# A change to a kernel

A Trainium2 kernel in raw Bass for eight cores. Each change is traced through the code before it is run; then its result is given, and at the end why.

## The inputs

From the reference program:

~~~python
kernel_name = 'mk_recurrent_d1_jaxref_1024_c9a68d'
def setup_inputs(seed: int = 0):
    np.random.seed(seed)
    _w = jnp.asarray
    def _L0_attn_setup():
        import jax, jax.numpy as jnp
        import numpy as np
        B, L, E, H, G, W, D = (2, 4096, 1024, 16, 2, 256, 64)
        def _rope(q, k, sin, cos):
            qe, qo = (q[..., ::2], q[..., 1::2])
            ke, ko = (k[..., ::2], k[..., 1::2])
            q_rot = jnp.concatenate([qe * cos - qo * sin, qe * sin + qo * cos], axis=-1)
            k_rot = jnp.concatenate([ke * cos - ko * sin, ke * sin + ko * cos], axis=-1)
            return (q_rot, k_rot)
        key = jax.random.key(seed)
        ks = jax.random.split(key, 8)
        kv_dim = E // (H // G)
        s = 0.02
        return {'x': jax.random.normal(ks[0], (B, L, E), jnp.float32), 'Wq1': jax.random.normal(ks[1], (E, E), jnp.float32) * s, 'Wq2': jax.random.normal(ks[2], (E, E), jnp.float32) * s, 'Wk1': jax.random.normal(ks[3], (E, kv_dim), jnp.float32) * s, 'Wk2': jax.random.normal(ks[4], (E, kv_dim), jnp.float32) * s, 'Wv': jax.random.normal(ks[5], (E, kv_dim), jnp.float32) * s, 'Wout': jax.random.normal(ks[6], (E, E), jnp.float32) * s, 'bout': jnp.zeros((E,), jnp.float32), 'lq1': jnp.full((D,), 0.1, jnp.float32), 'lk1': jnp.full((D,), 0.1, jnp.float32), 'lq2': jnp.full((D,), -0.1, jnp.float32), 'lk2': jnp.full((D,), -0.1, jnp.float32)}
    _L0_attn_in = _L0_attn_setup()
    def _L0_ffn_setup():
        import jax, jax.numpy as jnp
        import numpy as np
        DIM = 1024
        HIDDEN = 3072
        SCALE = 1.0 / 127.0
        def _dequant(w_int, dtype):
            return w_int.astype(dtype) * jnp.asarray(SCALE, dtype)
        key = jax.random.key(seed)
        k_x, k_g, k_u, k_d = jax.random.split(key, 4)
        x = jax.random.normal(k_x, (4, 2048, DIM), dtype=jnp.float32)
        w_gate = jax.random.randint(k_g, (HIDDEN, DIM), -127, 128, dtype=jnp.int32)
        w_up = jax.random.randint(k_u, (HIDDEN, DIM), -127, 128, dtype=jnp.int32)
        w_down = jax.random.randint(k_d, (DIM, HIDDEN), -127, 128, dtype=jnp.int32)
        return {'x': x, 'w_gate': w_gate, 'w_up': w_up, 'w_down': w_down}
    _L0_ffn_in = _L0_ffn_setup()
    _d = {
        "L0_attn_x": _L0_attn_in["x"],
        "L0_attn_Wq1": _L0_attn_in["Wq1"],
        "L0_attn_Wq2": _L0_attn_in["Wq2"],
        "L0_attn_Wk1": _L0_attn_in["Wk1"],
        "L0_attn_Wk2": _L0_attn_in["Wk2"],
        "L0_attn_Wv": _L0_attn_in["Wv"],
        "L0_attn_Wout": _L0_attn_in["Wout"],
        "L0_attn_bout": _L0_attn_in["bout"],
        "L0_attn_lq1": _L0_attn_in["lq1"],
        "L0_attn_lk1": _L0_attn_in["lk1"],
        "L0_attn_lq2": _L0_attn_in["lq2"],
        "L0_attn_lk2": _L0_attn_in["lk2"],
        "L0_ffn_w_gate": _L0_ffn_in["w_gate"],
        "L0_ffn_w_up": _L0_ffn_in["w_up"],
        "L0_ffn_w_down": _L0_ffn_in["w_down"],
    }
    _x0 = _d["L0_attn_x"]
    _d["L0_attn_x"] = jax.random.normal(jax.random.fold_in(jax.random.key(seed), 1), (2, 16384, 1024), dtype=_x0.dtype)
    del _x0
    return _d
~~~

## The kernel

This version passes the check below. Parts that the changes do not touch are left out, as marked.

~~~python
import numpy as np
from contextlib import ExitStack
import concourse.bass as bass
import concourse.mybir as mybir
from concourse.bass_utils import run_bass_kernel_spmd
F32 = mybir.dt.float32
BF16 = mybir.dt.bfloat16
I32 = mybir.dt.int32
AF = mybir.ActivationFunctionType
ALU = mybir.AluOpType
AX = mybir.AxisListType
B, L, E, H, G, W, D = 2, 16384, 1024, 16, 2, 256, 64
HID = 3072
NCORE = 8
QPC = 4096
NW = 16
AW = 2176
ACH = AW // 128
EPS = 1e-5
HALF127 = 0.5 / 127.0
CY = 0.25 / 127.0 ** 3
BLK = [(0, 512), (512, 512), (1024, 512), (1536, 512), (2048, 128)]
XSLOT = [0, 1, 2, 0, 1]
PBS = ([(0, j) for j in range(6)] + [(1, j) for j in range(6)]
# ... lines 25 to 27 left out
NPB = len(PBS)
PB_OF = {bj: i for i, bj in enumerate(PBS)}
V_AFTER = {14: 0, 17: 1, 26: 2, 35: 3, 37: 4}
T_BEFORE = {2: 4, 3: 5, 4: 6, 5: 7, 10: 8, 12: 9, 14: 10, 16: 11, 19: 12, 21: 13, 23: 14, 25: 15, 26: 16,
            28: 17, 30: 18, 32: 19, 34: 20, 36: 21, 38: 22, 40: 23, 42: 24}
T_OF = {ch: i for i, ch in T_BEFORE.items()}
ST_AFTER = {0: 5, 1: 6, 2: 7}
ST_AFTER.update({T_OF[ch] - 4: ch for ch in range(8, 25)})
TAB_AT = {3: 2, 16: 3, 19: 4}
CAST_AT = {34: 0, 37: 1, 40: 2, 43: 3}
WDC_AT = {12: 0, 17: 1, 22: 2, 27: 3, 32: 4}
WDC_BEAT = {40: 5, 52: 6, 64: 7}
WO_BEAT = 24
Q_AT = {22 + 2 * n: divmod(n, 4) for n in range(8)}
# ... lines 42 to 44 left out
    for ch in range(4):
# ... lines 46 to 55 left out
AUX, NAUX = _aux_numbers()
def _store_counts():
    tot, out = [0, 0, 0, 0], []
    for i, (b, j) in enumerate(PBS):
        tot[i % 4] += 16 * (8 if j == 8 else 1)
        out.append(tot[i % 4])
    return out, tot
EO_AFTER, EO_ALL = _store_counts()
def _x_slots():
    seen, slots, nth = [0, 0, 0, 0], [], []
    for ch in range(17 + 32):
        s = ch % 4 if ch < NP1 else (ch - NP1) % 2
        seen[s] += 1
        slots.append(s)
        nth.append(seen[s])
    return slots, nth
XS, XN = _x_slots()
BEATS = []
for _g in range(4):
    for _m in range(24):
        for _h in range(2):
            BEATS += [("G", _g, _m, _h), ("U", _g, _m, _h)]
    for _h in range(2):
        for _i in range(8):
            _m = _i if _h == 0 else 7 - _i
            BEATS += [("D0", _g, _m, _h), ("D1", _g, _m, _h), ("D2", _g, _m, _h), ("O", _g, _m, _h)]
NB = len(BEATS)
NU = 256
NQD = NU // 4
RL, RA, RT = 3, 6, 7
LV = lambda q: {14: 13, 15: 11, 31: 13}.get(q, 16)
def ub(u):
    if u < 64:
        return (15 * u) // 8
    return 121 + (49 * (u - u % 2 - 64)) // 20 + 2 * (u % 2)
U_AT = {}
for _u in range(NU):
    U_AT.setdefault(ub(_u), []).append(_u)
SCORES_AT = {}
for _u in range(NU):
    SCORES_AT.setdefault(ub(_u - 1) if _u >= 64 and _u % 2 else ub(_u), []).append(_u)
V_AT = {}
for _q in range(NQD):
    _b = ub(4 * _q + 3) + LV(_q)
    V_AT.setdefault(next((x for x in (_b, _b - 1, _b - 2) if x in SCORES_AT), _b), []).append(_q)
def _tenants():
    ffn, ring, by_beat, by_quad = 0, [], {}, {}
    for b in range(NB + 20):
        for q in V_AT.get(b, []):
            by_quad[q] = len(ring)
            ring.append(("a", q + 1))
        if b < NB and BEATS[b][0] in ("G", "U", "D0", "O"):
            by_beat[b] = (len(ring), ffn)
            ring.append(("d", ffn + 1))
            ffn += 1
    return ring, by_beat, by_quad, ffn
RING, RB, RQ, NFF = _tenants()
TH_OF, _n = {}, 0
# ... lines 114 to 117 left out
TH_B = sorted(TH_OF)
O_B = [b for b in range(NB) if BEATS[b][0] == "O"]
O_OF = {b: i for i, b in enumerate(O_B)}
GB = lambda i: 160 * (i // 24) + 4 * (i % 24)
CASTS = lambda i: i < 48
STORED = lambda i: 24 <= i < 48
def _gate_up_loads():
    slots = [(0, 1, 2, 5, 3, 4)[i % 6] if i < 18 else i % 3 for i in range(96)]
    nth = [sum(1 for j in range(i + 1) if slots[j] == s and CASTS(j) == CASTS(i)) for i, s in enumerate(slots)]
    prev = [max([j for j in range(i) if slots[j] == s], default=-1) for i, s in enumerate(slots)]
    return slots, nth, prev
WS, WN, WPREV = _gate_up_loads()
LATE_CAST = {}
# ... lines 131 to 134 left out
FFN_OF = lambda b: RB[b][1]
# ... lines 136 to 146 left out
        uses.append((s, sum(1 for x in loads if x[1] == s)))
    return loads, uses
WD_LOADS, WD_USES = _down_loads()
def _tables():
    inv = np.exp(np.arange(0, D, 2, dtype=np.float64) * (-np.log(10000.0) / D))
    freqs = np.concatenate([inv, inv, inv, inv])
    tabs = []
    for qq in range(4):
        ang = freqs[:, None] * (2048 * qq + np.arange(AW, dtype=np.float64))[None, :]
        s, c = np.sin(ang).astype(np.float32), np.cos(ang).astype(np.float32)
        tabs.append(np.ascontiguousarray(np.stack([s, c], axis=1)))
    return tabs
def build_nc():
    nc = bass.Bass("TRN2", target_bir_lowering=False, dynamic_dma_scratch_size=8192)
    ap = lambda name, shape, dt, kind: nc.dram_tensor(name, shape, dt, kind=kind).ap()
# ... lines 162 to 177 left out
    with ExitStack() as ctx:
        mksem = lambda n: ctx.enter_context(nc.semaphore(n))
        at = [(nc.sbuf_base + 31) // 32 * 32]
        def sb(name, shape, dt, over=None):
            size = int(np.prod(shape[1:])) * (2 if dt == BF16 else 4)
            off = at[0] if over is None else over
            if over is None:
                at[0] += (size + 31) // 32 * 32
            return nc.alloc_sbuf_tensor_at(name, shape, dt, offset=off)
        ident = sb("ident", [128, 128], BF16)
        zbias = sb("zbias", [128, 1], F32)
        ones1 = sb("ones1", [1, 128], F32)
        nhalf = sb("nhalf", [128, 1], F32)
        lamt = sb("lamt", [128, 8], F32)
        dots = sb("dots", [1, 130], F32)
        bo_sb = sb("bo_sb", [128, 16], F32)
        bnb = sb("bnb", [128, 2, 12], F32)
        mvb = sb("mvb", [128, 2, 2], F32)
        veps = sb("veps", [128, 2], F32)
        rstd = sb("rstd", [128, 49], F32)
        nmr = sb("nmr", [128, 49], F32)
        negm = sb("negm", [128, 4, 4], F32)
        zs = sb("zs", [128, 4, 4], F32)
        rz = sb("rz", [128, 4, 4], F32)
        o_h = at[0]
        h_sb = sb("h_sb", [128, 24, 1024], BF16)
        w_pair = [sb(f"w_pair{j}", [128, 8, 2, 128], BF16, over=o_h + 4096 * j) for j in range(9)]
        wv_sb = sb("wv_sb", [128, 8, 128], BF16, over=o_h + 4096 * 9)
        o_a = at[0]
        a_sb = [sb(f"a_sb{i}", [128, 8, 512], BF16) for i in range(3)]
        xna = [sb(f"xna{i}", [128, 8, 512], BF16, over=o_a + 8192 * i) for i in range(3)]
        xn_fm = sb("xn_fm", [128, 8, 1024], BF16)
# ... lines 210 to 214 left out
        wo_sb = sb("wo_sb", [128, 8, 8, 128], BF16)
        k_sb = sb("k_sb", [128, 2, AW], BF16)
        v_tm = sb("v_tm", [128, ACH, 128], BF16)
        q_sb = [sb(f"q_sb{i}", [128, 2, 8, 256], BF16) for i in range(2)]
        o_p = at[0]
        p_sb = [sb(f"p_sb{i}", [128, 2, 2, 256], BF16) for i in range(4)]
# ... lines 221 to 227 left out
        o_th = at[0]
        th = [sb(f"th{i}", [128, 512], F32) for i in range(2)]
        gg = [sb(f"gg{i}", [128, 512], F32) for i in range(2)]
        xrow += [sb(f"xrow{i + 2}", [128, E], F32, over=o_th + 4096 * i) for i in range(2)]
        hu = [sb(f"hu{i}", [128, 512], BF16) for i in range(2)]
        xr = [sb(f"xr{i}", [128, E], BF16) for i in range(2)]
        o_xt = at[0]
        xt = [sb(f"xt{i}", [128, 512], F32) for i in range(3)]
        lv_sb = sb("lv_sb", [1, 256], F32, over=o_xt)
        ps = [ctx.enter_context(nc.psum_tensor(f"ps{i}", [128, 2, 512], F32)) for i in range(4)]
        aux_bank = lambda n: ps[3][:, n % 2, :]
        ring_bank = lambda r: (ps[3], ps[3], ps[2], ps[2])[r % 4][:, r % 2, :]
        score_ps = lambda u: ps[u % 2][:].rearrange("p h (a k) -> p h a k", k=256)
        s_const = mksem("s_const")
        s_iden = mksem("s_iden")
        s_lv = mksem("s_lv")
        s_bo = mksem("s_bo")
        s_bs = mksem("s_bs")
        s_lm = mksem("s_lm")
        s_le = mksem("s_le")
        s_lc = mksem("s_lc")
        s_x = [mksem(f"s_x{i}") for i in range(4)]
# ... lines 250 to 271 left out
        s_wd = [mksem(f"s_wd{i}") for i in range(3)]
        s_xl = [mksem(f"s_xl{i}") for i in range(3)]
        s_so = [mksem(f"s_so{i}") for i in range(3)]
        s_ff = mksem("s_ff")
        s_th = mksem("s_th")
        s_dr = mksem("s_dr")
        s_ox = mksem("s_ox")
        s_s = mksem("s_s")
        s_mx = mksem("s_mx")
        s_p = mksem("s_p")
        s_rz = mksem("s_rz")
        s_pl = mksem("s_pl")
        s_A = mksem("s_A")
        s_T = [mksem(f"s_T{i}") for i in range(3)]
        s_av = mksem("s_av")
        s_ae = mksem("s_ae")
        rows_of = lambda ch: (x_attn[ch * 128:(ch + 1) * 128, :] if ch < ACH
                              else x_ffn[(ch - ACH) * 128:(ch - ACH + 1) * 128, :])
        unit = lambda u: (u // 16, (u // 8) % 2, u % 8)
        rows_beat = lambda ch: 160 * ((ch - NP1) // 8) + 90 + 7 * ((ch - NP1) % 8)
        ROWS_AT = {rows_beat(ch): ch for ch in range(NP1, 49)}
        def await_slot(e, i):
            if WPREV[i] >= 0:
                e.wait_ge(s_ff, FFN_OF(GB(WPREV[i]) + 3) + 1)
                await_store(e, WPREV[i])
        def await_tile(e, i):
            e.wait_ge((s_wc if CASTS(i) else s_w)[WS[i]], 16 * WN[i])
        def await_store(e, i):
            if STORED(i):
                e.wait_ge(s_gs[i % 8], 16 * ((i % 24) // 8 + 1))
        with nc.Block("all") as blk:
            @blk.sync
            def _(e):
                def load_rows(ch):
                    if 4 <= ch < 8:
                        e.wait_ge(s_no, ch - 3)
                    if ch >= NP1:
                        e.wait_ge(s_no, ch - 3 if ch == NP1 + 1 else ch - 1 if ch > NP1 + 1 else ch)
                    e.dma_start(out=xrow[XS[ch]][:], in_=rows_of(ch)).then_inc(s_x[XS[ch]], 16)
                def load_table(b):
                    tb, tn = BLK[b]
                    if b >= 3:
                        e.wait_ge(s_rv, PB_OF[b - 3, 8] + 1)
                    e.dma_start(out=tab_sb[b % 3][:, :, 0:tn],
                                in_=tab[:, :, tb:tb + tn]).then_inc(s_tab[b % 3], 16)
                def store_heads(i):
# ... lines 318 to 320 left out
                    if j < 8:
                        e.dma_start(out=scr_q[j, :, :, tb:tb + tn],
                                    in_=eo[i % 4][:, :, 0:tn]).then_inc(s_eo[i % 4], 16)
                        return
                    for a in range(4):
                        for o in range(2):
                            p0 = 64 * (a % 2) + 32 * o
                            e.dma_start(out=k_sb[p0:p0 + 32, a // 2, tb:tb + tn],
                                        in_=eo[i % 4][32 * a:32 * a + 32, o, 0:tn]).then_inc(s_eo[i % 4], 16)
                def load_q_part(pi, part):
                    h, o = divmod(part, 2)
                    n = 256 if pi < 8 else 128
                    rows = scr_q.rearrange("j (g h d) o t -> h o d (j g) t", g=2, h=2)[h, o]
                    e.dma_start(out=q_sb[pi % 2][32 * part:32 * part + 32, :, :, 0:n].rearrange("p a c t -> p (a c) t"),
                                in_=rows[:, :, 256 * pi:256 * pi + n]).then_inc(s_q[pi % 2], 16)
                def load_q(pi):
                    await_q(pi)
                    e.wait_ge(s_s, (4 * (pi - 2) + 2) * 8 + 8)
                    for part in range(4):
                        load_q_part(pi, part)
                def await_q(pi):
                    done = {}
                    for j in range(8):
                        i = PB_OF[pi // 2, j]
                        done[i % 4] = max(done.get(i % 4, 0), EO_AFTER[i])
                    for k in done:
                        e.wait_ge(s_eo[k], done[k])
                def load_gu(i):
                    await_slot(e, i)
                    await_store(e, i % 24 + 24)
                    e.dma_start(out=wgu[WS[i]][:], in_=scr_gu[i % 24]).then_inc(s_w[WS[i]], 16)
                def store_gu(i):
                    await_tile(e, i)
                    e.dma_start(out=scr_gu[i % 24], in_=wgu[WS[i]][:]).then_inc(s_gs[i % 8], 16)
                def load_wd(l):
                    m, s, after = WD_LOADS[l]
                    if l < 8:
                        e.wait_ge(s_cd[m], 16)
                    if l < 3:
                        tenant = max(i for i in range(18) if WS[i] == 3 + s)
                        e.wait_ge(s_ff, FFN_OF(GB(tenant) + 3) + 1)
                        await_store(e, tenant)
                    if after >= 0:
                        e.wait_ge(s_ff, FFN_OF(O_B[after]) + 1)
                    e.dma_start(out=wd_sb[s][:], in_=scr_wd[m]).then_inc(s_wd[s], 16)
                def transpose_rows(ch):
                    e.wait_ge(s_no, ch + 1)
                    c, g = (ch - ACH) % 8, (ch - ACH) // 8
                    e.wait_ge(s_ff, FFN_OF(160 * (g - 1) + 95) + 1)
                    e.dma_start_transpose(out=xn_fm[:, :, 128 * c:128 * c + 128],
                                          in_=xr[ch % 2][:]).then_inc(s_xt[ch % 2], 16)
                def transpose_pair(v):
                    qd = v // 2
                    if v == 0:
                        for s in range(4):
                            e.wait_ge(s_eo[s], EO_ALL[s])
                    if v % 2 == 0 and qd >= 2:
                        e.wait_ge(s_av, qd - 1)
                    e.wait_ge(s_A, 2 * v + 2)
                    e.dma_start_transpose(out=dT[qd % 2][:, 8 * (v % 2):8 * (v % 2) + 8, :],
                                          in_=d_sb[v % 3][:]).then_inc(s_T[v % 3], 16)
                def load_xt(o):
                    pz, m = o // 8, BEATS[O_B[o]][2]
                    if o >= 3:
                        e.wait_ge(s_so[o % 3], 16 * (o // 3))
                    e.dma_start(out=xt[o % 3][:], in_=x_res[pz, m]).then_inc(s_xl[o % 3], 16)
                def store_out(o):
                    pz, m = o // 8, BEATS[O_B[o]][2]
                    e.wait_ge(s_ox, o + 1)
                    e.dma_start(out=out[pz, m], in_=xt[o % 3][:]).then_inc(s_so[o % 3], 16)
# ... lines 391 to 406 left out
                for b in range(NB + 20):
                    for v in range(NU // 2):
                        if ub(2 * v + 1) + RT == b:
                            transpose_pair(v)
                    for i in range(24, 96):
                        if b == GB(WPREV[i]) + 4 and not CASTS(i):
                            load_gu(i)
                    for i in range(48):
                        if b == GB(i) + 1 and STORED(i):
                            store_gu(i)
                    for pi in range(2, 9):
                        if b == ub((4 * (pi - 2) + 2) * 8 + 7) + 2:
                            load_q(pi)
                    if b in ROWS_AT:
                        load_rows(ROWS_AT[b])
                    if b - 6 in ROWS_AT:
                        transpose_rows(ROWS_AT[b - 6])
                    while wd_next < len(WD_LOADS) and b >= (
                            76 + 4 * wd_next if WD_LOADS[wd_next][2] < 0 else O_B[WD_LOADS[wd_next][2]] + 1):
                        load_wd(wd_next)
                        wd_next += 1
                    for o in range(64):
                        if b == O_B[o] + 4:
                            store_out(o)
                        if b == (70 + 2 * o if o < 3 else O_B[o - 3] + 7):
                            load_xt(o)
                for s in range(3):
                    e.wait_ge(s_so[s], 16 * len(range(s, 64, 3)))
            @blk.gpsimd
            def _(e):
                def load_pair(j):
                    e.dma_start(out=w_pair[j][:].rearrange("p (r a) b c -> p r (a b c)", r=4),
                                in_=wqk[j].rearrange("p (r k) -> p r k", r=4),
                                max_dma_last_dim=2048).then_inc(s_wp[j], 16)
                def inverse_deviation(ch):
                    e.wait_ge(s_ve, ch + 1)
                    e.tensor_tensor(rstd[:, ch:ch + 1], veps[:, ch % 2:ch % 2 + 1], nhalf[:],
                                    ALU.pow).then_inc(s_pw, 1)
                    e.wait_ge(s_pw, ch + 1)
                    e.tensor_scalar(nmr[:, ch:ch + 1], mvb[:, ch % 2, 0:1], rstd[:, ch:ch + 1], -1.0,
                                    ALU.mult, ALU.mult).then_inc(s_nm, 1)
                def cast_gu(i):
                    await_slot(e, i)
                    if i == 3:
                        e.wait_ge(s_rv, PB_OF[2, 8] + 1)
                    if i in (4, 5):
                        e.wait_ge(s_rv, NPB)
                    e.dma_start(out=wgu[WS[i]][:].rearrange("p (r a) c -> p r (a c)", r=4),
                                in_=wgu_i[i % 24].rearrange("p (r k) -> p r k", r=4),
                                max_dma_last_dim=2048).then_inc(s_wc[WS[i]], 16)
                def convert_down(m):
                    e.dma_start(out=scr_wd[m].rearrange("p (a k) -> p a k", a=6),
                                in_=wd_i[m].rearrange("p (a k) -> p a k", a=6),
                                max_dma_last_dim=2048).then_inc(s_cd[m], 16)
                def rotate(i):
                    tn = BLK[PBS[i][0]][1]
                    e.wait_ge(s_rv, i + 1)
                    if i >= 4:
                        e.wait_ge(s_eo[i % 4], EO_AFTER[i - 4])
                    e.tensor_tensor(eo[i % 4][:, 0, 0:tn], r12[i % 2][:, 0, 0:tn], r12[i % 2][:, 1, 0:tn],
                                    ALU.subtract)
                    e.tensor_tensor(eo[i % 4][:, 1, 0:tn], r34[i % 2][:, 0, 0:tn], r34[i % 2][:, 1, 0:tn],
                                    ALU.add).then_inc(s_rq, 1)
                def scale_rows(u):
                    r = u % 4
                    e.wait_ge(s_rz, u + 1)
                    if u == 0:
                        e.wait_ge(s_lc, 4)
                    for h in range(2):
                        e.tensor_scalar(p_sb[r][:, h, 0, :], p_sb[r][:, h, 0, :], rz[:, r, 2 * h:2 * h + 1], CY,
                                        ALU.mult, ALU.mult)
                        ins = e.tensor_scalar(p_sb[r][:, h, 1, :], p_sb[r][:, h, 1, :],
                                              rz[:, r, 2 * h + 1:2 * h + 2], lamt[:, 1:2], ALU.mult, ALU.mult)
                        if h == 1:
                            ins.then_inc(s_pl, 1)
                def add_x(o):
                    e.wait_ge(s_dr, FFN_OF(O_B[o]) + 1)
                    e.wait_ge(s_xl[o % 3], 16 * (o // 3 + 1))
                    e.tensor_tensor(xt[o % 3][:], gg[o % 2][:], xt[o % 3][:], ALU.add).then_inc(s_ox, 1)
# ... lines 486 to 519 left out
            def _(e):
                def transposes(ch):
                    n = AUX["t", ch]
                    e.wait_ge(s_no, ch + 1)
                    if n >= 2:
                        e.wait_ge(s_ax, n - 1)
                    dst = aux_bank(n).bitcast(BF16)
                    for k in range(8):
                        ins = e.transpose(dst[:, k * 128:(k + 1) * 128], xr[ch % 2][:, k * 128:(k + 1) * 128],
                                          ident[:])
                        if k == 7:
                            ins.then_inc(s_au, 1)
                def project(i):
                    b, j = PBS[i]
# ... lines 534 to 538 left out
                    for o in range(2):
                        for k in range(8):
                            ins = e.matmul(ps[i % 3][:, o, 0:tn], w_pair[j][:, k, o, :],
                                           xna[XSLOT[b]][:, k, 0:tn], start=(k == 0), stop=(k == 7))
                            if o == 1 and k == 7:
                                ins.then_inc(s_pj, 1)
                def project_v(b):
                    n = AUX["v", b]
                    e.wait_ge(s_wv, 16)
                    e.wait_ge(s_ax, n - 1)
                    nc_ = BLK[b][1] // 128
                    for c in range(nc_):
                        for k in range(8):
                            ins = e.matmul(aux_bank(n)[:, c * 128:(c + 1) * 128],
                                           xna[XSLOT[b]][:, k, c * 128:(c + 1) * 128], wv_sb[:, k, :],
                                           start=(k == 0), stop=(k == 7))
                            if c == nc_ - 1 and k == 7:
                                ins.then_inc(s_au, 1)
                def take_bank(r):
                    if r < 2:
                        e.wait_ge(s_ax, NAUX)
                    elif r < 4:
                        e.wait_ge(s_rv, NPB)
                    else:
                        who, n = RING[r - 4]
                        if who == "a":
                            e.wait_ge(s_ae, n)
                        else:
                            e.wait_ge(s_dr, n)
                def scores(u):
                    n, qt, c = unit(u)
                    ch = n + qt
                    if u < 2:
                        e.wait_ge(s_rv, NPB - 2 + u)
                    else:
                        e.wait_ge(s_p, u - 1)
                    if u % 8 == 0:
                        e.wait_ge(s_q[(ch // 2) % 2], 64 * (ch // 4 + 1))
                        for b in range((n + 1) // 4 + 1):
                            i = PB_OF[b, 8]
                            e.wait_ge(s_eo[i % 4], EO_AFTER[i])
                    for p in range(2):
                        for h in range(2):
                            ins = e.matmul(score_ps(u)[:, h, p, :],
                                           q_sb[(ch // 2) % 2][64 * h:64 * h + 64, p, c,
                                                               128 * (ch % 2):128 * (ch % 2) + 128],
                                           k_sb[64 * h:64 * h + 64, p, 128 * n:128 * n + 256],
                                           start=(p == 0), stop=(p == 1))
                            if p == 1 and h == 1:
                                ins.then_inc(s_s, 1)
                def values(qd):
                    n = qd // 4
                    take_bank(RQ[qd])
                    for v in (2 * qd, 2 * qd + 1):
                        e.wait_ge(s_T[v % 3], 16 * (v // 3 + 1))
                    dst = ring_bank(RQ[qd])
                    src = dT[qd % 2][:].rearrange("p (u h k) q -> p u h k q", h=2, k=2)
                    for kb in range(2):
                        for h in range(2):
                            ins = e.matmul(dst[64 * h:64 * h + 64, :], v_tm[:, n + kb, 64 * h:64 * h + 64],
                                           src[:, :, h, kb, :], start=(kb == 0), stop=(kb == 1))
                            if kb == 1 and h == 1:
                                ins.then_inc(s_av, 1)
                def gate_up(b, up):
                    g, m, half = BEATS[b][1:]
                    i = 24 * g + m
                    take_bank(RB[b][0])
                    if half == 0 and not up:
                        await_tile(e, i)
                        if m == 0 and g == 0:
                            e.wait_ge(s_ax, AUX["t", NP1 - 1] + 1)
                        elif m == 0:
                            e.wait_ge(s_xt[0], 64 * g)
                            e.wait_ge(s_xt[1], 64 * g)
                    for k in range(8):
                        ins = e.matmul(ring_bank(RB[b][0]), wgu[WS[i]][:, 8 * up + k, :],
                                       xn_fm[:, k, 512 * half:512 * half + 512], start=(k == 0), stop=(k == 7))
                        if k == 7:
                            ins.then_inc(s_ff, 1)
                def down(b, part):
                    g, m, half = BEATS[b][1:]
                    b0 = b - part
                    o = O_OF[b0 + 3]
                    if part == 0:
                        take_bank(RB[b0][0])
                        e.wait_ge(s_wd[WD_USES[o][0]], 16 * WD_USES[o][1])
                        if o % 8 == 0:
                            e.wait_ge(s_dr, FFN_OF(160 * g + 4 * 15 + 2 * half + 1) + 1)
                    if part == 2 and o % 8 == 0:
                        e.wait_ge(s_dr, FFN_OF(160 * g + 4 * 23 + 2 * half + 1) + 1)
                    for k in range(8 * part, 8 * part + 8):
                        ins = e.matmul(ring_bank(RB[b0][0]), wd_sb[WD_USES[o][0]][:, k, :],
                                       h_sb[:, k, 512 * half:512 * half + 512], start=(k == 0), stop=(k == 23))
                        if k == 23:
                            ins.then_inc(s_ff, 1)
                def project_out(b):
                    g, m, half = BEATS[b][1:]
                    hh = 2 * g + half
                    take_bank(RB[b][0])
                    if O_OF[b] == 0:
                        e.wait_ge(s_wo, 16)
                    if O_OF[b] % 8 == 0:
                        e.wait_ge(s_ae, 8 * (hh + 1))
                    for c in range(8):
                        ins = e.matmul(ring_bank(RB[b][0]), wo_sb[:, m, c, :], a_sb[hh % 3][:, c, :],
                                       start=(c == 0), stop=(c == 7))
                        if c == 7:
                            ins.then_inc(s_ff, 1)
                e.wait_ge(s_lm, 2)
                e.matmul(aux_bank(0)[:, 0:2], ones1[:], dots[:, 128:130], start=True, stop=True).then_inc(s_au, 1)
                e.wait_ge(s_iden, 16)
                for ch in range(4):
# ... lines 651 to 657 left out
                for b in range(NB):
                    for u in SCORES_AT.get(b, []):
                        scores(u)
                    for q in V_AT.get(b, []):
# ... lines 662 to 672 left out
            def _(e):
                def statistics(ch):
                    par, buf = ch % 2, xrow[XS[ch]]
                    e.wait_ge(s_x[XS[ch]], 16 * XN[ch])
                    if ch >= 2:
                        e.wait_ge(s_nm, ch - 1)
                    e.bn_stats(bnb[:, par, 0:6], buf[:, 0:512])
                    e.bn_stats(bnb[:, par, 6:12], buf[:, 512:1024]).then_inc(s_st, 1)
                    e.wait_ge(s_st, ch + 1)
                    e.bn_aggr(mvb[:, par, :], bnb[:, par, :]).then_inc(s_mv, 1)
                    e.wait_ge(s_mv, ch + 1)
                    e.tensor_scalar(veps[:, par:par + 1], mvb[:, par, 1:2], EPS, None, ALU.add).then_inc(s_ve, 1)
                def rope(i):
# ... lines 686 to 690 left out
                    if i >= 2:
                        e.wait_ge(s_rq, i - 1)
                    src, tb = ps[i % 3][:, :, 0:tn], tab_sb[b % 3]
                    if j < 8:
                        e.tensor_tensor(r12[i % 2][:, :, 0:tn], src, tb[:, ::-1, 0:tn], ALU.mult)
                        e.tensor_tensor(r34[i % 2][:, :, 0:tn], src, tb[:, 0:2, 0:tn], ALU.mult).then_inc(s_rv, 1)
                    else:
                        e.scalar_tensor_tensor(r12[i % 2][:, :, 0:tn], src, 0.125, tb[:, ::-1, 0:tn],
                                               ALU.mult, ALU.mult)
                        e.scalar_tensor_tensor(r34[i % 2][:, :, 0:tn], src, 0.125, tb[:, 0:2, 0:tn],
                                               ALU.mult, ALU.mult).then_inc(s_rv, 1)
                def maxima(u):
                    e.wait_ge(s_s, u + 1)
                    e.tensor_reduce(negm[:, u % 4, :].rearrange("p (a b) -> p a b", b=2), score_ps(u),
                                    AX.X, ALU.max, negate=True).then_inc(s_mx, 1)
                def reciprocals(u):
                    e.wait_ge(s_p, u + 1)
                    e.reciprocal(rz[:, u % 4, :], zs[:, u % 4, :]).then_inc(s_rz, 1)
                def combine(u):
                    v = u // 2
                    e.wait_ge(s_pl, u + 1)
                    if v >= 3:
                        e.wait_ge(s_T[v % 3], 16 * (v // 3))
                    e.tensor_tensor(d_sb[v % 3][:, 512 * (u % 2):512 * (u % 2) + 512].rearrange("p (h k) -> p h k", h=2),
                                    p_sb[u % 4][:, :, 0, :], p_sb[u % 4][:, :, 1, :], ALU.add).then_inc(s_A, 1)
                def gate(b):
                    i = TH_OF[b]
                    e.wait_ge(s_th, i + 1)
                    e.scalar_tensor_tensor(hu[(b // 2) % 2][:], th[i % 2][:], 1.0, ring_bank(RB[b][0]),
                                           ALU.add, ALU.mult).then_inc(s_dr, 1)
                def up(b):
                    g, m, half = BEATS[b][1:]
                    e.wait_ge(s_ff, FFN_OF(b) + 1)
                    e.wait_ge(s_dr, FFN_OF(b))
                    e.tensor_tensor(h_sb[:, m, 512 * half:512 * half + 512], ring_bank(RB[b][0]),
                                    hu[((b - 1) // 2) % 2][:], ALU.mult).then_inc(s_dr, 1)
                def gate_down(b):
                    i, o = TH_OF[b], O_OF[b + 3]
                    e.wait_ge(s_th, i + 1)
                    if o == 0:
                        e.wait_ge(s_bs, 1)
                    if o >= 2:
                        e.wait_ge(s_ox, o - 1)
                    e.scalar_tensor_tensor(gg[o % 2][:], th[i % 2][:], 1.0, ring_bank(RB[b][0]),
                                           ALU.add, ALU.mult).then_inc(s_dr, 1)
                def gated(b):
                    m, o = BEATS[b][2], O_OF[b]
                    e.wait_ge(s_ff, FFN_OF(b) + 1)
                    e.wait_ge(s_dr, FFN_OF(b))
                    e.scalar_tensor_tensor(gg[o % 2][:], ring_bank(RB[b][0]), bo_sb[:, 8 + m:9 + m], gg[o % 2][:],
                                           ALU.add, ALU.mult).then_inc(s_dr, 1)
# ... lines 742 to 748 left out
                e.tensor_reduce(dots[:, 128:129], dots[:, 0:64], AX.X, ALU.add)
                e.tensor_reduce(dots[:, 129:130], dots[:, 64:128], AX.X, ALU.add).then_inc(s_lm, 1)
                for ch in range(4):
                    statistics(ch)
# ... lines 753 to 756 left out
                e.wait_ge(s_lc, 2)
                e.tensor_scalar(lamt[:, 6:7], lamt[:, 5:6], 0.1, 0.9, ALU.max, ALU.min).then_inc(s_lc, 1)
                e.wait_ge(s_lc, 3)
                e.tensor_scalar(lamt[:, 1:2], lamt[:, 6:7], -CY, None, ALU.mult).then_inc(s_lc, 1)
# ... lines 761 to 786 left out
            def _(e):
                def normalise(ch):
                    e.wait_ge(s_nm, ch + 1)
                    if 2 <= ch < NP1 + 2:
                        e.wait_ge(s_au, AUX["t", ch - 2] + 1)
                    elif ch >= NP1 + 2:
                        e.wait_ge(s_xt[ch % 2], 16 * ((ch - 2 - NP1) // 2 + 1))
                    e.activation(xr[ch % 2][:], xrow[XS[ch]][:], AF.Identity, bias=nmr[:, ch:ch + 1],
                                 scale=rstd[:, ch:ch + 1]).then_inc(s_no, 1)
                def load_rows(ch):
                    e.wait_ge(s_no, ch - 3)
                    e.dma_start(out=xrow[XS[ch]][:], in_=rows_of(ch)).then_inc(s_x[XS[ch]], 16)
                def evict_rows(ch):
# ... lines 800 to 810 left out
                    e.activation(dst, aux_bank(n).bitcast(BF16).rearrange("p (k t) -> p k t", k=8), AF.Identity,
                                 bias=zbias[:], scale=1.0).then_inc(s_ax, 1)
                def evict_v(b):
                    n, tn = AUX["v", b], BLK[b][1]
                    e.wait_ge(s_au, n + 1)
                    e.activation(v_tm[:, 4 * b:4 * b + tn // 128, :].rearrange("p a b -> p (a b)"),
                                 aux_bank(n)[:, 0:tn], AF.Identity, bias=zbias[:], scale=1.0).then_inc(s_ax, 1)
                def tanh(b):
                    i = TH_OF[b]
                    e.wait_ge(s_ff, FFN_OF(b) + 1)
                    if i >= 2:
                        e.wait_ge(s_dr, FFN_OF(TH_B[i - 2]) + 1)
                    e.activation(th[i % 2][:], ring_bank(RB[b][0]), AF.Tanh, bias=zbias[:],
                                 scale=HALF127 if BEATS[b][0] == "G" else CY).then_inc(s_th, 1)
                def exps(u, h):
                    if h == 0:
                        e.wait_ge(s_mx, u + 1)
                        if u == 0:
                            e.wait_ge(s_rq, NPB)
                        if u >= 4:
                            e.wait_ge(s_A, u - 3)
                    for p in range(2):
                        i = 2 * h + p
                        ins = e.activation(p_sb[u % 4][:, h, p, :], score_ps(u)[:, h, p, :], AF.Exp,
                                           bias=negm[:, u % 4, i:i + 1], scale=1.0,
                                           accum_out=zs[:, u % 4, i:i + 1])
                        if i == 3:
                            ins.then_inc(s_p, 1)
                def evict_a(qd):
                    t, ch = divmod(qd, 2)
                    n, qt = divmod(t, 2)
                    hh = n // 2
                    tok = 256 * (n % 2) + 128 * qt
                    e.wait_ge(s_av, qd + 1)
                    if hh >= 3 and qd % 8 == 0:
                        e.wait_ge(s_ff, FFN_OF(O_B[8 * (hh - 3) + 7]) + 1)
                    e.activation(a_sb[hh % 3][:, 4 * ch:4 * ch + 4, tok:tok + 128],
                                 ring_bank(RQ[qd]).rearrange("p (c q) -> p c q", c=4), AF.Identity,
                                 bias=zbias[:], scale=1.0).then_inc(s_ae, 1)
                e.dma_start(out=lv_sb[:], in_=lvec).then_inc(s_lv, 16)
                e.wait_ge(s_const, 1)
                e.wait_ge(s_au, 1)
                e.activation(lamt[:, 2:4], aux_bank(0)[:, 0:2], AF.Exp, bias=zbias[:], scale=1.0).then_inc(s_le, 1)
                e.wait_ge(s_le, 1)
                e.activation(lamt[:, 7:8], zbias[:], AF.Identity, bias=zbias[:], scale=1.0).then_inc(s_ax, 1)
                for ch in range(4):
                    normalise(ch)
# ... lines 858 to 866 left out
                    if i in V_AFTER:
                        evict_v(V_AFTER[i])
                for b in range(NB + 20):
                    if 1 <= b <= NB and BEATS[b - 1][0] == "G":
                        tanh(b - 1)
                    if 3 <= b <= NB + 2 and BEATS[b - 3][0] == "D0":
                        tanh(b - 3)
                    for u in U_AT.get(b, []):
                        exps(u, 0)
                        if u >= 64 and u % 2:
                            exps(u, 1)
                    for u in U_AT.get(b - 1, []):
                        if u < 64 or u % 2 == 0:
                            exps(u, 1)
                    for q in V_AT.get(b - 1, []):
                        evict_a(q)
                    if b - 4 in ROWS_AT:
                        normalise(ROWS_AT[b - 4])
    return nc
_BUILD_CACHE = {}
def _get_nc():
    if "nc" not in _BUILD_CACHE:
        _BUILD_CACHE["nc"] = build_nc()
    return _BUILD_CACHE["nc"]
def make_in_maps(x, wq1, wq2, wk1, wk2, wv, wout, bout, lvec, wg, wu, wd):
    c = np.ascontiguousarray
    tabs = _tables()
    heads = lambda w, n: w.reshape(8, 128, n, 32, 2)
    q1, q2, k1, k2 = heads(wq1, 16), heads(wq2, 16), heads(wk1, 2), heads(wk2, 2)
    pairs = [q[:, :, 4 * j:4 * j + 4] for q in (q1, q2) for j in range(4)]
    pairs.append(np.concatenate([k1, k2], axis=2))
    wqk = c(np.stack([t.transpose(1, 0, 4, 2, 3).reshape(128, 2048) for t in pairs]))
    wv_t = c(wv.reshape(8, 128, 128).transpose(1, 0, 2).reshape(128, 1024))
    wo_t = c(wout.reshape(8, 128, 8, 128).transpose(1, 2, 0, 3).reshape(128, 8192))
    tile = lambda w: w.reshape(24, 128, 8, 128).transpose(0, 3, 2, 1)
    wgu = c(np.concatenate([tile(wg), tile(wu)], axis=2).reshape(24, 128, 2048))
    wd_t = c(wd.reshape(8, 128, 24, 128).transpose(0, 3, 2, 1).reshape(8, 128, 3072))
# ... lines 904 to 936 left out
~~~

## The check

Each version is built for the chip and then run in the instruction-level simulator with its race detector on. The run must end, and the outputs must be finite and agree with the reference within bounds. A version can fail by a data race, a semaphore race, a deadlock, NaN or inf, wrong values, a read of memory that it has not written, or a refusal by the build. The simulator fills memory that was never written with NaN and refuses most reads of bytes that still belong to an earlier tile. The race detector takes semaphore waits and drains, with what follows from them, as order. Queue order serves between TensorE's matmuls and transposes, except in the row-tile case below; on another engine it does not order a compute instruction's write after an earlier compute instruction's read, whatever the distance. It also counts as data races, when nothing orders them, two engines on one PSUM bank and 32-partition quadrant, reads included; two matmuls from different row tiles of one tiling mode into one bank and quadrant; and two Pool instructions in which different Q7 cores both read or both write the same 16 partitions, the cores being counted from each operand's start partition. A wait on an engine's compute instruction covers its earlier compute instructions. Most reads of SBUF or PSUM bytes last written under another tensor's name are refused, padding included.

## Change 1, to the kernel above

~~~diff
--- before.py
+++ after.py
@@ -82,7 +82,22 @@
 NB = len(BEATS)
 NU = 256
 NQD = NU // 4
+def unit(u):
+    if u < 64:
+        return u // 16, (u // 8) % 2, u % 8
+    if u < 72:
+        return 4, 0, u - 64
+    if u < 248:
+        r = u - 72
+        return 4 + r // 16 + r % 2, 1 - r % 2, (r % 16) // 2
+    return 15, 1, u - 248
+MERGED = lambda u: 72 <= u < 248
+PAIRED = lambda u: u >= 64
 RL, RA, RT = 3, 6, 7
+CM_OF = {u: 1 + sum(MERGED(x) for x in range(0, u, 2)) for u in range(0, NU, 2)}
+CHUNK = lambda u: unit(u)[0] + unit(u)[1]
+Q_LAST = {pi: max(u for u in range(NU) if CHUNK(u) // 2 == pi) for pi in range(9)}
+A_DONE = [1 + max(u // 4 for u in range(NU) if unit(u)[0] // 2 == hh) for hh in range(8)]
 LV = lambda q: {14: 13, 15: 11, 31: 13}.get(q, 16)
 def ub(u):
     if u < 64:
@@ -93,7 +108,7 @@
     U_AT.setdefault(ub(_u), []).append(_u)
 SCORES_AT = {}
 for _u in range(NU):
-    SCORES_AT.setdefault(ub(_u - 1) if _u >= 64 and _u % 2 else ub(_u), []).append(_u)
+    SCORES_AT.setdefault(ub(_u - 1) if PAIRED(_u) and _u % 2 else ub(_u), []).append(_u)
 V_AT = {}
 for _q in range(NQD):
     _b = ub(4 * _q + 3) + LV(_q)
@@ -197,6 +212,7 @@
         rstd = sb("rstd", [128, 49], F32)
         nmr = sb("nmr", [128, 49], F32)
         negm = sb("negm", [128, 4, 4], F32)
+        cmax = sb("cmax", [128, 2, 4, 3], F32)
         zs = sb("zs", [128, 4, 4], F32)
         rz = sb("rz", [128, 4, 4], F32)
         o_h = at[0]
@@ -234,10 +250,16 @@
         o_xt = at[0]
         xt = [sb(f"xt{i}", [128, 512], F32) for i in range(3)]
         lv_sb = sb("lv_sb", [1, 256], F32, over=o_xt)
-        ps = [ctx.enter_context(nc.psum_tensor(f"ps{i}", [128, 2, 512], F32)) for i in range(4)]
+        ps_all = ctx.enter_context(nc.psum_tensor("ps_all", [128, 8, 512], F32))
+        ps = [ps_all[:, 2 * i:2 * i + 2, :] for i in range(4)]
         aux_bank = lambda n: ps[3][:, n % 2, :]
         ring_bank = lambda r: (ps[3], ps[3], ps[2], ps[2])[r % 4][:, r % 2, :]
-        score_ps = lambda u: ps[u % 2][:].rearrange("p h (a k) -> p h a k", k=256)
+        merged_ps = lambda p, h: ps_all[:, 2 * p + h, 0:384]
+        def score_ps(u):
+            if MERGED(u):
+                k0 = 128 * (u % 2)
+                return ps_all[:, 0:4, k0:k0 + 256].rearrange("q (a h) k -> q h a k", h=2)
+            return ps[u % 2].rearrange("p h (a k) -> p h a k", k=256)
         s_const = mksem("s_const")
         s_iden = mksem("s_iden")
         s_lv = mksem("s_lv")
@@ -278,6 +300,7 @@
         s_ox = mksem("s_ox")
         s_s = mksem("s_s")
         s_mx = mksem("s_mx")
+        s_cm = mksem("s_cm")
         s_p = mksem("s_p")
         s_rz = mksem("s_rz")
         s_pl = mksem("s_pl")
@@ -287,7 +310,6 @@
         s_ae = mksem("s_ae")
         rows_of = lambda ch: (x_attn[ch * 128:(ch + 1) * 128, :] if ch < ACH
                               else x_ffn[(ch - ACH) * 128:(ch - ACH + 1) * 128, :])
-        unit = lambda u: (u // 16, (u // 8) % 2, u % 8)
         rows_beat = lambda ch: 160 * ((ch - NP1) // 8) + 90 + 7 * ((ch - NP1) % 8)
         ROWS_AT = {rows_beat(ch): ch for ch in range(NP1, 49)}
         def await_slot(e, i):
@@ -335,7 +357,7 @@
                                 in_=rows[:, :, 256 * pi:256 * pi + n]).then_inc(s_q[pi % 2], 16)
                 def load_q(pi):
                     await_q(pi)
-                    e.wait_ge(s_s, (4 * (pi - 2) + 2) * 8 + 8)
+                    e.wait_ge(s_s, Q_LAST[pi - 2] + 1)
                     for part in range(4):
                         load_q_part(pi, part)
                 def await_q(pi):
@@ -415,7 +437,7 @@
                         if b == GB(i) + 1 and STORED(i):
                             store_gu(i)
                     for pi in range(2, 9):
-                        if b == ub((4 * (pi - 2) + 2) * 8 + 7) + 2:
+                        if b == ub(Q_LAST[pi - 2]) + 2:
                             load_q(pi)
                     if b in ROWS_AT:
                         load_rows(ROWS_AT[b])
@@ -568,31 +590,49 @@
                 def scores(u):
                     n, qt, c = unit(u)
                     ch = n + qt
+                    if MERGED(u) and u % 2:
+                        return
                     if u < 2:
                         e.wait_ge(s_rv, NPB - 2 + u)
+                    elif MERGED(u) or MERGED(u - 2):
+                        e.wait_ge(s_p, u - u % 2)
                     else:
                         e.wait_ge(s_p, u - 1)
                     if u % 8 == 0:
                         e.wait_ge(s_q[(ch // 2) % 2], 64 * (ch // 4 + 1))
-                        for b in range((n + 1) // 4 + 1):
+                        for b in range(min(ch + 1, ACH - 1) // 4 + 1):
                             i = PB_OF[b, 8]
                             e.wait_ge(s_eo[i % 4], EO_AFTER[i])
                     for p in range(2):
                         for h in range(2):
-                            ins = e.matmul(score_ps(u)[:, h, p, :],
-                                           q_sb[(ch // 2) % 2][64 * h:64 * h + 64, p, c,
-                                                               128 * (ch % 2):128 * (ch % 2) + 128],
-                                           k_sb[64 * h:64 * h + 64, p, 128 * n:128 * n + 256],
-                                           start=(p == 0), stop=(p == 1))
+                            qs = q_sb[(ch // 2) % 2][64 * h:64 * h + 64, p, c, 128 * (ch % 2):128 * (ch % 2) + 128]
+                            if MERGED(u):
+                                ins = e.matmul(merged_ps(p, h), qs, k_sb[64 * h:64 * h + 64, p, 128 * n:128 * n + 384],
+                                               start=True, stop=True)
+                            else:
+                                ins = e.matmul(score_ps(u)[:, h, p, :], qs,
+                                               k_sb[64 * h:64 * h + 64, p, 128 * n:128 * n + 256],
+                                               start=(p == 0), stop=(p == 1))
                             if p == 1 and h == 1:
-                                ins.then_inc(s_s, 1)
+                                ins.then_inc(s_s, 2 if MERGED(u) else 1)
                 def values(qd):
-                    n = qd // 4
+                    n = unit(4 * qd)[0]
                     take_bank(RQ[qd])
                     for v in (2 * qd, 2 * qd + 1):
                         e.wait_ge(s_T[v % 3], 16 * (v // 3 + 1))
                     dst = ring_bank(RQ[qd])
                     src = dT[qd % 2][:].rearrange("p (u h k) q -> p u h k q", h=2, k=2)
+                    if MERGED(4 * qd):
+                        for w in range(2):
+                            for kb in range(2):
+                                for h in range(2):
+                                    ins = e.matmul(dst[64 * h:64 * h + 64, 256 * w:256 * w + 256],
+                                                   v_tm[:, n + w + kb, 64 * h:64 * h + 64],
+                                                   src[:, w::2, h, kb, :],
+                                                   start=(w == 0 and kb == 0), stop=(w == 1 and kb == 1))
+                                    if w == 1 and kb == 1 and h == 1:
+                                        ins.then_inc(s_av, 1)
+                        return
                     for kb in range(2):
                         for h in range(2):
                             ins = e.matmul(dst[64 * h:64 * h + 64, :], v_tm[:, n + kb, 64 * h:64 * h + 64],
@@ -638,7 +678,7 @@
                     if O_OF[b] == 0:
                         e.wait_ge(s_wo, 16)
                     if O_OF[b] % 8 == 0:
-                        e.wait_ge(s_ae, 8 * (hh + 1))
+                        e.wait_ge(s_ae, A_DONE[hh])
                     for c in range(8):
                         ins = e.matmul(ring_bank(RB[b][0]), wo_sb[:, m, c, :], a_sb[hh % 3][:, c, :],
                                        start=(c == 0), stop=(c == 7))
@@ -700,9 +740,22 @@
                         e.scalar_tensor_tensor(r34[i % 2][:, :, 0:tn], src, 0.125, tb[:, 0:2, 0:tn],
                                                ALU.mult, ALU.mult).then_inc(s_rv, 1)
                 def maxima(u):
+                    if MERGED(u):
+                        if u % 2 == 0:
+                            maxima_merged(u)
+                        return
                     e.wait_ge(s_s, u + 1)
                     e.tensor_reduce(negm[:, u % 4, :].rearrange("p (a b) -> p a b", b=2), score_ps(u),
                                     AX.X, ALU.max, negate=True).then_inc(s_mx, 1)
+                def maxima_merged(u):
+                    i = u // 2
+                    e.wait_ge(s_s, u + 2)
+                    e.tensor_reduce(cmax[:, i % 2].rearrange("q (h a) k -> q h a k", a=2),
+                                    ps_all[:, 0:4, 0:384].rearrange("q (a h) (k c) -> q h a k c", h=2, c=128),
+                                    AX.X, ALU.max, negate=True).then_inc(s_cm, 1)
+                    e.wait_ge(s_cm, CM_OF[u])
+                    e.tensor_tensor(negm[:, u % 4:u % 4 + 2, :], cmax[:, i % 2, :, 0:2].rearrange("q i w -> q w i"),
+                                    cmax[:, i % 2, :, 1:3].rearrange("q i w -> q w i"), ALU.min).then_inc(s_mx, 2)
                 def reciprocals(u):
                     e.wait_ge(s_p, u + 1)
                     e.reciprocal(rz[:, u % 4, :], zs[:, u % 4, :]).then_inc(s_rz, 1)
@@ -837,15 +890,24 @@
                         if i == 3:
                             ins.then_inc(s_p, 1)
                 def evict_a(qd):
-                    t, ch = divmod(qd, 2)
-                    n, qt = divmod(t, 2)
-                    hh = n // 2
-                    tok = 256 * (n % 2) + 128 * qt
+                    n, qt, c = unit(4 * qd)
+                    hh, tok = n // 2, 256 * (n % 2) + 128 * qt
                     e.wait_ge(s_av, qd + 1)
-                    if hh >= 3 and qd % 8 == 0:
-                        e.wait_ge(s_ff, FFN_OF(O_B[8 * (hh - 3) + 7]) + 1)
-                    e.activation(a_sb[hh % 3][:, 4 * ch:4 * ch + 4, tok:tok + 128],
-                                 ring_bank(RQ[qd]).rearrange("p (c q) -> p c q", c=4), AF.Identity,
+                    if MERGED(4 * qd) and n % 2 == 1 and hh >= 2 and c == 0:
+                        e.wait_ge(s_ff, FFN_OF(O_B[8 * (hh - 2) + 7]) + 1)
+                    if not MERGED(4 * qd):
+                        e.activation(a_sb[hh % 3][:, c:c + 4, tok:tok + 128],
+                                     ring_bank(RQ[qd]).rearrange("p (c q) -> p c q", c=4), AF.Identity,
+                                     bias=zbias[:], scale=1.0).then_inc(s_ae, 1)
+                        return
+                    src = ring_bank(RQ[qd]).rearrange("p (w c q) -> p w c q", w=2, c=2)
+                    if n % 2 == 0:
+                        e.activation(a_sb[hh % 3][:, c:c + 2, 128:384].rearrange("p c (w q) -> p w c q", w=2),
+                                     src, AF.Identity, bias=zbias[:], scale=1.0).then_inc(s_ae, 1)
+                        return
+                    e.activation(a_sb[hh % 3][:, c:c + 2, 384:512], src[:, 0], AF.Identity,
+                                 bias=zbias[:], scale=1.0)
+                    e.activation(a_sb[(hh + 1) % 3][:, c:c + 2, 0:128], src[:, 1], AF.Identity,
                                  bias=zbias[:], scale=1.0).then_inc(s_ae, 1)
                 e.dma_start(out=lv_sb[:], in_=lvec).then_inc(s_lv, 16)
                 e.wait_ge(s_const, 1)
@@ -873,10 +935,10 @@
                         tanh(b - 3)
                     for u in U_AT.get(b, []):
                         exps(u, 0)
-                        if u >= 64 and u % 2:
+                        if PAIRED(u) and u % 2:
                             exps(u, 1)
                     for u in U_AT.get(b - 1, []):
-                        if u < 64 or u % 2 == 0:
+                        if not PAIRED(u) or u % 2 == 0:
                             exps(u, 1)
                     for q in V_AT.get(b - 1, []):
                         evict_a(q)
~~~

### Trace

**Step 1, the diff in order.**
- `unit` moves to module level. Units 72..247 become pairs sharing a query chunk; `MERGED`, `PAIRED`, `CM_OF`, `CHUNK`, `Q_LAST`, `A_DONE` are added.
- `SCORES_AT` and the exps loop use `PAIRED(u)`, still u >= 64.
- SBUF gains `cmax` (96 bytes per partition).
- PSUM becomes one tensor `ps_all` with views `ps`. Merged scores use banks 0..3, columns 0:384.
- Semaphore `s_cm` is added; merged steps raise `s_s` and `s_mx` by 2.
- `load_q` uses `Q_LAST`.
- `scores`, `values`, `maxima`, `evict_a` get merged branches.
- `project_out` waits `s_ae` for `A_DONE[hh]` instead of `8 * (hh + 1)`.
- `ub`, `LV`, `V_AT`, `RING` and `BEATS` have no changed rule.

**Step 2, the unit map.** u=72: r=0, n=4, qt=1, c=0. u=73: n=5, qt=0, c=0; both are chunk 5. u=88: n=5, qt=1, chunk 6. u=134: r=62, n=4+3=7, qt=1, c=7. u=247: r=175, n=15, qt=0, c=7, chunk 15. u=248: n=15, qt=1, chunk 16. Every (n, qt, c) occurs once, so the map is a permutation.

**Step 3, score banks.** Is any merged column missing or overwritten too soon? The write is `ps_all[:, 2 * p + h, 0:384]` with `start=True`. Row tile h=0 takes banks 0 and 2, and h=1 takes 1 and 3, so row tiles never share a bank. The ring uses `ps[2]` and `ps[3]`, banks 4..7. Keys reach 128*14+384 = 2176 = AW at most. `scores(72)` waits `s_p` >= 72, `scores(74)` waits 74, and `scores(248)` and `scores(249)` both wait 248 through `MERGED(u - 2)`. All readers of the banks have finished by then.

**Step 4, key and query readiness.** The loop runs to `min(ch + 1, ACH - 1) // 4`. At ch=15 that is block 4, which holds key chunk 16. Merged chunks change at 72, 88, 104 and so on, all multiples of 8, so each change meets the `s_q` wait. `Q_LAST` gives 23, 55, 87, the same numbers as the removed formula, and `s_s` reaches 88 after unit pair 86/87.

**Step 5, the maxima.** The reduce reads dims h, a, k, c: four free dims, which fits the 4-D tensor layout named in the Trainium skill's SBUF page. It writes `cmax` at index 2h+a, matching i=2h+p in `exps`. The `ALU.min` of negated maxima over chunks (0,1) and (1,2) is the negated window maximum. `s_cm` >= `CM_OF[72]` = 1 orders the second instruction after the first.

Could a later reduce overwrite `cmax` before its read? `maxima_merged(u + 2)` waits on `s_s`, whose scores waited for `s_p` >= u+2, whose exps waited for `s_mx` >= u+2, raised by that very read. The same chain protects `negm`.

**Step 6, increments of 2.** The Trainium skill's overview says compute semaphores go up by 1. Whether 2 is refused is not stated by any printed check. Arithmetically, `s_s` and `s_mx` reach 74 after the first pair, which satisfies the waits for 73 and 74.

**Step 7, values.** For qd=18 the quad holds (n=4,c0), (5,c0), (4,c1), (5,c1). `src[:, w::2, h, kb, :]` picks window w for c and c+1, N=256. Only w=0, kb=0 has `start`. By the Trainium skill's PSUM page it clears the whole bank's bits on the written quadrants, so w=1, kb=0 finds clear bits and overwrites, then kb=1 adds. The sums are right.

**Step 8, eviction.** For even n, windows go to tokens 128:256 and 256:384 of hh. For odd n, they go to 384:512 of hh and 0:128 of hh+1. Reuse of `a_sb[(hh + 1) % 3]` is guarded at c=0 by the end of projection hh-2. For n=5, `O_B[7]` = 127, while the eviction of qd=22 falls near beat 203. That guard is met in time.

**Step 9, the other direction: does `project_out` wait for values that its own queue issues later?** `A_DONE` by hand:
- hh=0: 8. hh=1: u up to 63, so 16.
- hh=2: (n=5, qt=1) runs over even u 88..102; 102//4 = 25, so 26.
- hh=3: (n=7, qt=1) runs over even u 120..134; 134//4 = 33, so 34. The former constant was 32.

hh=2 first. `O_B[16]` = 160+96+3 = 259. Quad 25 ends with u=103: `ub(103)` = 121 + 1862//20 + 2 = 216, plus 16 is 232. This is before 259, so it is met.

hh=3 next. `O_B[24]` is g=1, half=1, i=0: 160+96+32+3 = 291. At that beat `O_OF[b] % 8 == 0`, hh = 2*1+1 = 3, and TensorE executes `e.wait_ge(s_ae, A_DONE[hh])` for 34. Quad 33 ends with u=135: `ub(135)` = 121 + (49*70)//20 + 2 = 121+171+2 = 294. `LV(33)` is 16, so `V_AT` holds it at 310, or 308 at the earliest.

Scores for pair 134/135 are themselves in `SCORES_AT[ub(134)]` = beat 292. Both lie after beat 291 in TensorE's own loop `for b in range(NB)`.

**Step 10, can anything else supply the count?** `s_ae` rises only in `evict_a`, once per quad, and `evict_a(33)` waits `s_av` >= 34, raised only by `values(33)` on TensorE. `values(33)` stands behind the blocked `project_out`. The cycle is TensorE at 291 → `s_ae` 34 → ScalarE → `s_av` 34 → TensorE at about 310.

With the former 32, quad 31 had `ub(127)` = 274 and `LV(31)` = 13, thus 287, just before 291; the special entry 13 served exactly that margin. The beat dispatch in TensorE's loop is partly left out, but `_tenants` places the O tenant of 291 before quad 33 in the same ring, so the order agrees.

**Step 11, one repeat as a check.** hh=5: `A_DONE` is 50, quad 49 ends at u=199, `ub(199)` = 451, values near 467, while `O_B[40]` = 451. The same fault would return there.

**Step 12, weighing.** Banks, indices, `has_written` bits, `cmax` reuse and `a_sb` reuse close. The increment of 2 is a small open doubt about the build. The wait for 34 at beat 291 cannot be satisfied on any schedule, since `values(33)`, which its producer waits for, comes later on the waiting engine's queue. The forecast is a deadlock in group 1's second half, before any output from that projection.

Verdict before the run: it deadlocks (chance of passing: 3 in 100).

### Result

The version deadlocked.

~~~text
DeadlockException: Deadlock detected!
simulate(): machine quiescent with 5 timeline(s) still parked — deadlock:
  Core 0: PE waits for ACT, ACT waits for DVE, DVE waits for PE.
  Core 0: PE is stuck at I-8095 (EventSemaphore, just before kernel.py:683): s_ae (Sem194) is 32 and must be >= 34. ACT I-17223 (Activation, kernel.py:910) would add 1, but comes 35 instructions after I-17188, where ACT is stuck; 31 more instructions would add to it.
  Core 0: ACT is stuck at I-17188 (EventSemaphore, just before kernel.py:887): s_mx (Sem184) is 134 and must be >= 135. DVE I-14071 (TensorTensor, kernel.py:757) would add 2, but comes 3 instructions after I-14068, where DVE is stuck; 64 more instructions would add to it.
  Core 0: DVE is stuck at I-14068 (EventSemaphore, just before kernel.py:753): s_s (Sem183) is 134 and must be >= 136. PE I-8108 (Matmult, kernel.py:610) would add 2, but comes 13 instructions after I-8095, where PE is stuck; 64 more instructions would add to it.
  Core 0: PL is stuck at I-2565 (EventSemaphore, just before kernel.py:498): s_rz (Sem187) is 133 and must be >= 134. DVE I-14076 (Reciprocal, kernel.py:761) would add 1, but comes 8 instructions after I-14068, where DVE is stuck; 122 more instructions would add to it.
  Core 0: SP is stuck at I-790 (EventSemaphore, just before kernel.py:387): s_ff (Sem179) is 241 and must be >= 242. PE I-8103 (Matmult, kernel.py:683) would add 1, but comes 8 instructions after I-8095, where PE is stuck; 270 more instructions would add to it.
~~~

## Trying a fix

Steps 9 and 10 found it: TensorE, at group 1's second projection, waits for `s_ae` 34 at 32, behind its own `scores(134)`, which DVE needs for `s_s` 136. `ub` must bring quad 33, and step 11's quad 49, before beats 291 and 451; merging stays.

~~~diff
--- before.py
+++ after.py
@@ -99,9 +99,9 @@
 Q_LAST = {pi: max(u for u in range(NU) if CHUNK(u) // 2 == pi) for pi in range(9)}
 A_DONE = [1 + max(u // 4 for u in range(NU) if unit(u)[0] // 2 == hh) for hh in range(8)]
-LV = lambda q: {14: 13, 15: 11, 31: 13}.get(q, 16)
+LV = lambda q: {14: 13, 15: 11, 33: 14}.get(q, 16)
 def ub(u):
     if u < 64:
         return (15 * u) // 8
-    return 121 + (49 * (u - u % 2 - 64)) // 20 + 2 * (u % 2)
+    return 121 + (43 * (u - u % 2 - 64)) // 20 + 2 * (u % 2)
 U_AT = {}
 for _u in range(NU):
~~~

`ub(135)` becomes 273, so `values(33)` falls at 287, before 291. Quad 49 falls by 427, before 451. Pair gaps remain 4 or 5 beats. The `a_sb` guards stay ahead: quad 54 falls near 471, after `O_B[39]` = 447. The risk is a wait in the left-out DVE or Pool loops that the denser pairs reorder, or wrong values hidden behind the deadlock; the first 64 units already run denser. Chance of passing: 87 in 100.

The patched version passed the check.

The deadlock is gone and no hidden fault appeared, though the patched version was not run on a chip. The patch cures by issuing the producers earlier. All merged pairs and waits remain, and attention units from 68 on move earlier against fixed feed-forward beats. The cause's "behind its own `scores(134)`" is reversed: the wait stands before those scores. Neither changed line was run alone, so the new `LV` entry is not proven necessary: with the usual 16, `V_AT` would hold quad 33 at 288, still before 291.

## Why change 1 failed

The rule is code arithmetic: a queue cannot wait for a count when the producer, or something that the producer waits for, comes later on that same queue. Here the producer `evict_a(33)` is on ScalarE and waits for `values(33)` on TensorE. Before the change, each half-group `hh` took 32 consecutive units, so hh=3 ended with unit 127 and 32 evictions were enough, and quad 31 stood at `ub(127)` + `LV(31)` = 274 + 13 = 287, ahead of beat 291. A chip would hang too; the hang page of the Trainium skill lists unsatisfiable semaphore waits as a cause.

The trace in hindsight. Steps 9 and 10 decided the verdict, and their cycle holds. TensorE's dispatch is partly left out, so step 10 leaned on the order in `_tenants`, and the message confirms it. Its remark that the entry 13 in `LV` served exactly that margin goes beyond the code: with the usual 16, quad 31's values would stand at 274 + 16 = 290, still before 291, so the entry gives slack and does not decide the order.

The doubt in step 6 is settled for the tools: the program built, and the message lists increments of 2 on `s_s` and `s_mx`. It says nothing about the chip. The second occurrence in step 11 was not reached by the failing run. The patched version still asks for 50 there, but issues quad 49 by beat 427, before 451.

To carry over. When a change reorders work units under a fixed beat schedule, recompute each consumer's required count and compare its beat with the beats of all instructions on the same in-order queue that the count depends on, directly or through other engines, particularly where the new grouping crosses an old block boundary.
